# A change to a kernel

A Trainium2 kernel in raw Bass. Each change is traced through the code before it is run; then its result is given, and at the end why.

## The inputs

From the reference program:

~~~python
kernel_name = 'mk_xattn_ffn_d2_seqx_r8_12bbb5'
~~~

The reference program's inputs, by name, type and shape:

~~~text
x: float32 [4, 512, 128]
ctx_1024: float32 [4, 32, 128]
L0_xattn_ln_m_g: float32 [128]
L0_xattn_ln_m_b: float32 [128]
L0_xattn_ln_l_g: float32 [128]
L0_xattn_ln_l_b: float32 [128]
L0_xattn_Wq: float32 [128, 1024]
L0_xattn_Wkv: float32 [128, 2048]
L0_xattn_Wout: float32 [1024, 128]
L0_ffn_router_w: float32 [128, 8]
L0_ffn_router_b: float32 [8]
L0_ffn_w1: float32 [8, 128, 1024]
L0_ffn_w2: float32 [8, 512, 128]
L1_xattn_w_q: float32 [128, 128]
L1_xattn_w_kv: float32 [128, 16]
L1_xattn_w_concat: float32 [128, 128]
L1_ffn_Wr: float32 [128, 8]
L1_ffn_Wg: float32 [8, 128, 256]
L1_ffn_Wu: float32 [8, 128, 256]
L1_ffn_Wd: float32 [8, 256, 128]
~~~

## The kernel

This version passes the check below. Parts that the changes do not touch are left out, as marked.

~~~python
from contextlib import ExitStack
import concourse.bass as bass
from concourse import mybir
F32 = mybir.dt.float32
F32R = mybir.dt.float32r
I32 = mybir.dt.int32
U32 = mybir.dt.uint32
ALU = mybir.AluOpType
ACT = mybir.ActivationFunctionType
AX = mybir.AxisListType
P = 128
BANK = 512
EPS = 1e-5
class Steps:
    def __init__(self, sem, names):
        self.sem, self.names = sem, names
    def at(self, run, name):
        return self.sem, run * len(self.names) + self.names.index(name) + 1
def rounds(background, order, steps, lanes):
    for _ in range(steps):
        for job in background[:lanes]:
            try:
                name = next(job)
            except StopIteration:
                background.remove(job)
                continue
            if name is not None:
                order.append(name)
def build(nc, x, ctx, lnm_g, lnm_b, lnl_g, lnl_b, Wq, Wkv, Wout, rw, rb, w1, w2, cq, ckv, cc, Wr, Wg, Wu, Wd, out):
    B, S, D = x.shape
    M = ctx.shape[1]
    INNER = Wq.shape[1]
    DH = 64
    H = INNER // DH
    E = rw.shape[1]
    F_B = w2.shape[1]
    F_D = Wd.shape[1]
    HC = 16
    DC = D // HC
    TPB = S // P
    NT = B * TPB
    KT = S // P
    TOPS_OF = TPB + 1
    PAIRS = H // 2
    N = B * S
    ROW = D + 2
    TILES_B = (N - E) // P + E
    TILES_D = (2 * N - E) // P + E
    KNOWN = [(B - 1, B), (2, 3, B)]
    FIRST = [(0, *(-(-((w + 1) * k * S - E * (P - 1)) // P) - w for k in KNOWN[w][:-1])) for w in range(2)]
    EARLY = [FIRST[0][1], FIRST[1][1]]
    LAG = (1, 2)
    GROUP = 4
    RING = 12
    OTS = GROUP + 2
    ALL = B * PAIRS
    assert D == P and B * M == P and S == BANK and HC * M == BANK
    with ExitStack() as stack:
        def sb(name, *shape, dt=F32):
            return stack.enter_context(nc.sbuf_tensor(name, [P, *shape], dt))
        def sem(name):
            return stack.enter_context(nc.semaphore(name))
        X = sb("X", NT, D)
        NRM = sb("NRM", TPB, ROW)
        WC = sb("WC", 4, D)
        WKREP = WC[:, 3, :]
        CTX, CTXN, CT = (WC[:, i, :] for i in range(3))
        STATS = sb("STATS", B, TPB, 6)
        MV = sb("MV", B, TPB, 2)
        RSTD = sb("RSTD", B, TPB)
        NMR = sb("NMR", B, TPB)
        MINUS_HALF = sb("MINUS_HALF", TPB)
        IDENT = sb("IDENT", P)
        ONES = sb("ONES", P)
        GAINS = sb("GAINS", 4)
        GROWS = WC[0:4, 3, :]
        XT = sb("XT", S)
        CTH = sb("CTH", P, dt=F32R)
        CTL = sb("CTL", P, dt=F32R)
        CTRAW = sb("CTRAW", P)
        WOUT = sb("WOUT", PAIRS, D)
        KCH = sb("KCH", PAIRS, P, dt=F32R)
        KCF = sb("KCF", PAIRS, P)
        TOPS = sb("TOPS", TPB, 2, 2)
        TOPT = sb("TOPT", P + 16 * TPB)
        MINUS = sb("MINUS", P, dt=F32R)
        with ExitStack() as queries:
            QF = queries.enter_context(nc.sbuf_tensor("QF", [P, GROUP, S], F32))
            TOPROW = queries.enter_context(nc.sbuf_tensor("TOPROW", [P, GROUP, S], F32R))
        BIG = sb("BIG", 3, KT * INNER)
        V = BIG[:, 1:3, :].rearrange("p k (t n) -> p k t n", t=KT)
        VC = sb("VC", B, PAIRS // GROUP, P)
        PT = sb("PT", 4, KT, S)
        PTT = PT[:, :, :, :].rearrange("p a k n -> p (a k n)").rearrange("p (r t h n) -> p r t h n", r=2, t=KT, h=2)
        PTC = sb("PTC", 2, 2, S)
        WA = PT[:, 0:2, :, :].rearrange("p a k n -> p (a k n)")[:, 0:3 * INNER]
        PSUMS = sb("PSUMS", 2, 2, S)
        ROWS_F = sb("ROWS_F", GROUP + 1, 32)
        REC = sb("REC", S)
        RECS = sb("RECS", S, dt=F32R)
        SPREAD_F = PT[:, 2, 0, :].rearrange("p (a n) -> p a n", a=GROUP)
        MINUS_F = PT[:, 2, 1, 0:P]
        SPREAD = sb("SPREAD", GROUP, P, dt=F32R)
        OT = sb("OT", OTS, S)
        RW = sb("RW", 2, E)
        RB = sb("RB", E)
        RBT = RB[:, :].unsqueeze(1).broadcast_to([P, TPB, E])
        TIE = sb("TIE", TPB, E)
        ROUT = sb("ROUT", 2, 6, TPB, E)
        RSM = sb("RSM", 2, 8, TPB)
        PLACE = sb("PLACE", 2, 3, TPB, E)
        SLOT = sb("SLOT", 2, 2, TPB, dt=I32)
        RUN = sb("RUN", 2, NT + 1, E)
        LOWER = sb("LOWER", P)
        TOKEN = sb("TOKEN", 2 * NT)
        EMPTY = sb("EMPTY", ROW)
        LIST_ROWS = [E * N + TILES_B * P, E * N + TILES_D * P]
        NUMBERS = [sb(f"NUMBERS_{w}", LIST_ROWS[i] // P, dt=I32)[:, :] for i, w in enumerate("bd")]
        LIN = sb("LIN", E * NT)
        INCL = sb("INCL", E, E)
        TAB = sb("TAB", 4, E)
        ROW_OF = sb("ROW_OF", TILES_D, dt=I32)
        DONE = sb("DONE", E)
        NEXT = sb("NEXT", E)
        LINB = sb("LINB", TILES_D)
        W_OF = sb("W_OF", TILES_D, dt=I32)
        KREP = PT[:, 1, 0, 0:P]
        VREP = sb("VREP", B, DC)
        with ExitStack() as first:
            def sb1(name, *shape):
                return first.enter_context(nc.sbuf_tensor(name, [P, *shape], F32R))
            WH = sb1("WH", 3, INNER)
            WL = sb1("WL", 3, INNER)
            XTH = sb1("XTH", 2, S)
            XTL = sb1("XTL", 2, S)
            QH = sb1("QH", 2, S)
            QL = sb1("QL", 2, S)
            KH = sb1("KH", 2, S)
            KL = sb1("KL", 2, S)
        W2ALL = sb("W2ALL", E * F_B)
        SIL = sb("SIL", 3, BANK)
        XGT = sb("XGT", 3, P)
        XG = sb("XG", RING, ROW)
        PASSED = sb("PASSED", TILES_D, E)
        SHIFT = sb("SHIFT", TILES_D, E)
        HAS = sb("HAS", E, NT)
        TAB8 = sb("TAB8", E, E)
        LINROW = sb("LINROW", 2, TILES_D)
        WS = sb("WS", 4, BANK)
        YS = sb("YS", 8, P)
        CMASK = sb("CMASK", HC)
        CMASK4 = sb("CMASK4", 4)
        CTREP = PT[:, 0, 2, :].rearrange("p (b c k) -> p b c k", b=B, c=4)
        C_BUFS = PTC[:, :, :, :].rearrange("p a b n -> p (a b n)")
        KBD = C_BUFS[:, 0:B * P].rearrange("p (b h k) -> p b h k", b=B, h=4)
        TOPC = C_BUFS[:, BANK:2 * BANK].rearrange("p (t c n) -> p t c n", t=TPB, c=4)
        TOPROWC = C_BUFS[:, 2 * BANK:3 * BANK]
        MINUSC = C_BUFS[:, 3 * BANK:3 * BANK + P]
        VBD = C_BUFS[:, 3 * BANK + P:3 * BANK + P + B * 32].rearrange("p (b n) -> p b n", b=B)
        SUMBD = C_BUFS[:, 3 * BANK + P + B * 32:3 * BANK + P + (B + 1) * 32]
        PSUM = stack.enter_context(nc.psum_tensor("PSUM", [P, 8, BANK], F32))
        W1G, W1U = BIG[:, 0, :], BIG[:, 1, :]
        WGUALL = BIG[:, 0, :]
        WDALL = BIG[:, 1, 0:E * 2 * F_D]
        INTS = [PSUMS[:, 0, i, 0:E * NT].bitcast(I32) for i in range(2)]
        TOKEN_INTS = PSUMS[:, 0, 0, E * NT:E * NT + NT].bitcast(I32)
        NORMS = [BIG[:, 2, i * TPB * ROW:(i + 1) * TPB * ROW] for i in range(2 * B - 1)]
        NORM = [NORMS[b].rearrange("p (t n) -> p t n", t=TPB) for b in range(B)]
        NORM2 = [NORMS[B + b].rearrange("p (t n) -> p t n", t=TPB) for b in range(B - 1)] + [NRM[:, :, :]]
        FEAT = [OT[:, b, :] for b in range(B)]
        QT = [NORMS[b][:, 0:S] for b in range(B)]
        OC = PSUMS[:, :, 0, :]
        def dram(name, rows, width):
            return nc.dram_tensor(name, [rows, width], F32, kind="Internal").ap()
        LIST = [dram("lists_b", E * N + TILES_B * P, ROW), dram("lists_d", E * N + TILES_D * P, ROW)]
        RES = [dram("results_b", N + LIST_ROWS[0], D), dram("results_d", 2 * N + LIST_ROWS[1], D)]
# ... lines 177 to 181 left out
        s_gt, s_gk = sem("gains_turned"), sem("gains_kept")
        ld_w1, ld_w2, ld_d1, ld_d2 = (sem(f"ld_{n}") for n in ("w1", "w2", "d1", "d2"))
        cleared = [sem("cleared_b"), sem("cleared_d")]
        s_sent = [[sem(f"rows_{w}{i}") for i in "01"] for w in "bd"]
        s_x = [sem(f"list_tile_{i}") for i in range(8)]
        s_y = [sem(f"result_rows_{i}") for i in range(8)]
        s_back = [[sem(f"back_b{b}") for b in range(B)], [sem(f"back_d{b}") for b in range(B)]]
        s_stored = sem("stored")
        CONST = Steps(sem("consts"), ["ident0", "ident", "half", "ones", "empty", "numbers", "topt", "minus0", "rows0", "spread0",
                                      "minus1", "minus2", "rows1", "rows", "rows_c0", "rows_c1", "rows_c", "iota2", "iota1",
                                      "spread1", "spread", "tie", "lower", "incl0", "incl", "run", "next"])
        s_lin = sem("lin")
        s_jp = sem("jp")
        runs = ["ctx", ("a", 0)]
        for b in range(B):
            runs += [("a", b + 1)] * (b + 1 < B) + [("r0", b - 1)] * (b > 0)
        runs += [("r0", B - 1)]
        RUN_OF = {name: i for i, name in enumerate(runs)}
        LN = Steps(sem("ln"), ["stats", "aggr"])
        LNP = Steps(sem("ln_pool"), ["eps", "less", "rstd", "bias"])
        s_nrm = sem("normed")
        LNB = [Steps(sem(f"ln_{b}"), ["stats", "aggr"]) for b in range(B)]
        LNBP = [Steps(sem(f"ln_pool_{b}"), ["eps", "less", "rstd", "bias"]) for b in range(B)]
# ... lines 205 to 209 left out
        TURN_OF = {name: i + 1 for i, name in enumerate(turns)}
        s_tr = sem("lane_turned")
        CTD = Steps(sem("ctx_dve"), ["ct", "low", "raw"])
        s_cth = sem("ctx_high")
        XTD = Steps(sem("features_dve"), ["feat", "low"])
# ... lines 215 to 223 left out
        s_topt, s_toprow = sem("max_turned"), sem("max_rows")
# ... lines 225 to 241 left out
        TABLES = Steps(sem("tables"), ["has", "used", "mul", "shift", "incl", "incl2", "passed", "moved", "row", "row_of",
                                       "exp", "w_of"])
        EARLY_TABLES = Steps(sem("early_tables"), ["has", "used", "mul", "shift", "incl", "incl2", "passed", "moved", "row",
                                                   "row_of", "exp", "w_of", "done", "next", "base"])
        MID_TABLES = Steps(sem("mid_tables"), EARLY_TABLES.names)
# ... lines 247 to 251 left out
        CMASKS = Steps(sem("masks"), ["one", "from", "head", "topc", "minus0", "minus1", "minus2", "minus3", "minus4"])
        CD = Steps(sem("kv_dve"), ["wk", "ctrep", "krep", "vrep", "mask4"])
        CP = Steps(sem("kv_pe"), ["k", "v"])
        s_kb, s_vb = sem("kb"), sem("vb")
        s_taken = [sem("taken_b"), sem("taken_d")]
        CPP = [Steps(sem(f"c_pe{b}"), ["turn", "q", "top", "topturn", "scores", "sums", "pv", "made"]) for b in range(B)]
        CPA = [Steps(sem(f"c_act{b}"), ["feat", "q", "toprow", "exp0", "exp1"]) for b in range(B)]
        CPD = [Steps(sem(f"c_dve{b}"), ["top0", "top1", "rec", "normed"]) for b in range(B)]
        s_cadd = sem("c_added")
        TAKES_BANKS = {"values", "context_values", "qk", "top", "max_turn", "scores", "context_scores", "context_sums", "spread", "out", "a_turn", "r0_turn", "r0_logits", "r0_run"}
        ITERATION = (
# ... lines 263 to 265 left out
        def put(i, at, name, a):
            beside[i].setdefault(at, []).append((name, a))
# ... lines 268 to 323 left out
        last = 2 * B - 1
        for at in ITERATION:
# ... lines 326 to 339 left out
        order_a, place, out_at, sums_at = [], 0, {}, {}
# ... lines 341 to 354 left out
        SCORED = {step: i + 1 for i, step in enumerate(scored)}
        def scores_of(i):
            return SCORED["scores", (i, KT - 1)]
        def context_of(g):
            return SCORED["context_scores", g]
# ... lines 360 to 367 left out
        def rows_done(which, b):
            return s_sent[which][b % 2], 16 * TPB * (which + 1) * (b // 2 + 1)
        def over_e(v):
            return v.unsqueeze(2).broadcast_to([P, TPB, E])
        def stage(which):
            FF, tiles = (F_B, TILES_B) if which == 0 else (F_D, TILES_D)
            return FF, tiles, 0 if which == 0 else TILES_B
        HIDT = WS
        def tables_of(which, j):
            level = FIRST[which].index(j)
            steps = (EARLY_TABLES, MID_TABLES)[level] if level < len(FIRST[which]) - 1 else TABLES
            return steps, which if steps is not MID_TABLES else 0
        def table_made(which, j, name):
            steps, run = tables_of(which, j)
            return steps.at(run, name)
        def tile_banks(which, j):
            if which == 0:
                return (3 if j == 1 else 7, (2, 0)[j % 2], (6, 5)[j % 2]) if j < EARLY[0] else (6 + j % 2, (2, 0)[j % 2], 4 + j % 2)
            return (6, 5)[j] if j < 2 else 7, j % 3, (6, 3)[j % 2], 4 + j % 2
        def fetched(g):
            return s_x[g % 8], 16 * (g // 8 + 1)
        def scattered(g):
            return s_y[g % 8], 16 * (g // 8 + 1)
# ... lines 391 to 429 left out
            def gates_of(first, end):
                sp.dma_start(W1G.rearrange("p (e n) -> p e n", e=E)[:, first:end, :],
                             w1[first:end, :, 0:F_B].rearrange("e p n -> p e n")).then_inc(ld_w1, 16)
# ... lines 433 to 473 left out
        def pool_program(pool):
            pool.memset(IDENT[:, :], 0.0).then_inc(CONST.sem, 1)
            pool.wait_ge(*CONST.at(0, "ident0"))
            pool.affine_select(out=IDENT[:, :], in_=IDENT[:, :], compare_op=ALU.not_equal, fill=1.0, base=0,
                               pattern=[[-1, P]], channel_multiplier=1).then_inc(CONST.sem, 1)
            pool.memset(MINUS_HALF[:, :], -0.5).then_inc(CONST.sem, 1)
            pool.memset(ONES[:, :], 1.0).then_inc(CONST.sem, 1)
            pool.memset(EMPTY[:, :], 0.0).then_inc(CONST.sem, 1)
            for which in range(2):
                last = pool.iota(NUMBERS[which], [[P, LIST_ROWS[which] // P]], base=(which + 1) * N, channel_multiplier=1)
            last.then_inc(CONST.sem, 1)
            pool.wait_ge(*CONST.at(0, "half"))
            def constants():
                pool.memset(TOPT[:, :], 0.0).then_inc(CONST.sem, 1)
                pool.memset(MINUS_F, 0.0).then_inc(CONST.sem, 1)
                pool.memset(ROWS_F[:, :, :], 1.0).then_inc(CONST.sem, 1)
                pool.memset(SPREAD_F, 0.0).then_inc(CONST.sem, 1)
                for k in range(2):
                    pool.wait_ge(*CONST.at(0, f"minus{k}"))
                    pool.affine_select(out=MINUS_F, in_=MINUS_F, compare_op=ALU.not_equal, fill=-1.0, base=-64 * k,
                                       pattern=[[0, P]], channel_multiplier=1).then_inc(CONST.sem, 1)
                pool.wait_ge(*CONST.at(0, "rows0"))
                pool.memset(ROWS_F[:, 0:GROUP, 0:GROUP], 0.0).then_inc(CONST.sem, 1)
                pool.wait_ge(*CONST.at(0, "rows1"))
                for p in range(GROUP):
                    last = pool.memset(ROWS_F[:, p, p:p + 1], 1.0)
                last.then_inc(CONST.sem, 1)
                pool.memset(ROWS_F[:, GROUP, 0:GROUP], 1.0).then_inc(CONST.sem, 1)
                pool.wait_ge(*CONST.at(0, "rows_c0"))
                pool.affine_select(out=ROWS_F[:, GROUP, 0:GROUP], in_=ROWS_F[:, GROUP, 0:GROUP], compare_op=ALU.is_ge, fill=0.0,
                                   base=0, pattern=[[-M, GROUP]], channel_multiplier=1).then_inc(CONST.sem, 1)
                pool.wait_ge(*CONST.at(0, "rows_c1"))
                pool.affine_select(out=ROWS_F[:, GROUP, 0:GROUP], in_=ROWS_F[:, GROUP, 0:GROUP], compare_op=ALU.is_ge, fill=0.0,
                                   base=M - 1, pattern=[[M, GROUP]], channel_multiplier=-1).then_inc(CONST.sem, 1)
                pool.iota(TOKEN_INTS, [[S, B], [1, TPB]], base=0, channel_multiplier=TPB).then_inc(CONST.sem, 1)
                pool.iota(INTS[1][:, :], [[P, E * NT]], base=0, channel_multiplier=0).then_inc(CONST.sem, 1)
                for k in range(2):
                    pool.wait_ge(*CONST.at(0, f"spread{k}"))
# ... lines 512 to 521 left out
                pool.affine_select(out=LOWER[:, :], in_=ONES[:, :], compare_op=ALU.is_gt, fill=0.0, base=0, pattern=[[1, P]],
                                   channel_multiplier=-1).then_inc(CONST.sem, 1)
                pool.memset(INCL[:, :, :], 1.0).then_inc(CONST.sem, 1)
                pool.wait_ge(*CONST.at(0, "incl0"))
                pool.affine_select(out=INCL[:, :, :], in_=INCL[:, :, :], compare_op=ALU.is_ge, fill=0.0, base=0,
                                   pattern=[[1, E], [-1, E]], channel_multiplier=0).then_inc(CONST.sem, 1)
                for which in range(2):
                    for i in range(E):
# ... lines 530 to 532 left out
            def scale_and_bias(lane, made, normed, run, j, n, twice=False):
# ... lines 534 to 544 left out
                pool.tensor_tensor(NMR[:, j, 0:n], NMR[:, j, 0:n], RSTD[:, j, 0:n], ALU.mult).then_inc(made.sem, 1)
            def send(which, b, rows, parts):
                for k, t in parts:
                    pool.indirect_dma_start(
                        LIST[which], bass.IndirectOffsetOnAxis(ap=SLOT[:, b % 2, k, t:t + 1].bitcast(U32), axis=0),
                        rows[k][:, t, :], None).then_inc(s_sent[which][b % 2], 16)
            def scatter(which, j):
                g = stage(which)[2] + j
                pool.wait_ge(s_ysc, g + 1)
                pool.indirect_dma_start(
                    RES[which], bass.IndirectOffsetOnAxis(ap=XG[:, g % RING, D:D + 1].bitcast(U32), axis=0),
                    YS[:, g % 8, :], None).then_inc(s_y[g % 8], 16)
# ... lines 557 to 559 left out
            for name, a, place, banks in order_a:
# ... lines 561 to 579 left out
                elif name == "masks":
# ... lines 581 to 583 left out
                    pool.affine_select(out=CMASK[:, :], in_=CMASK[:, :], compare_op=ALU.is_ge, fill=0.0, base=0,
                                       pattern=[[-DC, HC]], channel_multiplier=1).then_inc(CMASKS.sem, 1)
                    pool.wait_ge(*CMASKS.at(0, "from"))
                    pool.affine_select(out=CMASK[:, :], in_=CMASK[:, :], compare_op=ALU.is_ge, fill=0.0, base=DC - 1,
                                       pattern=[[DC, HC]], channel_multiplier=-1).then_inc(CMASKS.sem, 1)
                    pool.wait_ge(s_rows, ALL // 2)
                    pool.wait_ge(s_bc, 4 * (2 * B - 1) + 2)
                    pool.memset(TOPC, 0.0).then_inc(CMASKS.sem, 1)
                    pool.memset(MINUSC, 0.0).then_inc(CMASKS.sem, 1)
                    for c in range(4):
                        pool.wait_ge(*CMASKS.at(0, f"minus{c}"))
                        pool.affine_select(out=MINUSC.rearrange("p (h k) -> p h k", h=4), in_=MINUSC.rearrange("p (h k) -> p h k", h=4),
                                           compare_op=ALU.not_equal, fill=-1.0, base=-32 * c, pattern=[[-1, 4], [0, M]],
                                           channel_multiplier=1).then_inc(CMASKS.sem, 1)
                    pool.tensor_copy(SUMBD.rearrange("p (h d) -> p h d", h=4),
                                     ROWS_F[:, GROUP, 0:4].unsqueeze(2).broadcast_to([P, 4, DC])).then_inc(s_vb, 1)
# ... lines 600 to 625 left out
        def scalar_program(act):
            def normalise(run, j, src, dst, n, made=LNP, normed=s_nrm):
                act.wait_ge(*made.at(run, "bias"))
                for t in range(n):
                    last = act.activation(dst(t), src(t), ACT.Identity, scale=RSTD[:, j, t:t + 1], bias=NMR[:, j, t:t + 1])
                last.then_inc(normed, 1)
            def x_of(b):
                return lambda t: X[:, b * TPB + t, :]
            def nrm(t):
                return NRM[:, t, 0:D]
            normalise(RUN_OF["ctx"], 1, lambda t: CTX, lambda t: CTXN, 1)
            def round_weights(w, ld):
                act.wait_ge(ld, 16)
                act.activation(WH[:, w, :], WA[:, w * INNER:(w + 1) * INNER], ACT.Copy).then_inc(s_wh, 1)
            def round_context_keys(part):
                act.wait_ge(s_kc, part + 1)
                act.activation(KCH[:, part * GROUP:(part + 1) * GROUP, :].rearrange("p n m -> p (n m)"), PSUM[:, 7 - part, :],
                               ACT.Copy).then_inc(s_kch, 1)
            def keep_weights(j):
                if j in (0, EARLY[0]):
                    act.wait_ge(*(TABLES if j else EARLY_TABLES).at(0, "w_of"))
                if j == 0:
                    act.wait_ge(ld_w1, 48)
                if j >= 2:
                    act.wait_ge(s_gu, j - 1)
                at = act.value_load(W_OF[0:1, j:j + 1], min_val=0, max_val=(E - 1) * BANK)
                act.activation(WS[:, 2 * (j % 2):2 * (j % 2) + 2, :], BIG[:, 0:2, bass.ds(at, BANK)], ACT.Copy).then_inc(s_ws, 1)
            def silu(which, j):
                FF, n_tiles, before = stage(which)
                g = before + j
                act.wait_ge(s_gu, g + 1)
                if which == 0 and j >= 3 or which == 1 and j < 3:
                    act.wait_ge(s_dn, g - 2)
                act.activation(SIL[:, g % 3, 0:FF], PSUM[:, tile_banks(which, j)[1], 0:FF], ACT.Silu).then_inc(s_sil, 1)
            def keep_hidden(j):
                g = TILES_B + j
                act.wait_ge(s_th, j + 1)
                act.activation(HIDT[:, j % 4, 0:F_D], PSUM[:, tile_banks(1, j)[3], 0:F_D], ACT.Copy).then_inc(s_ht, 1)
            def experts(which, first):
                n_tiles = stage(which)[1]
                if which == 0:
                    keep_weights(first)
                    keep_weights(first + 1)
                for j in range(first, n_tiles + which):
                    if j < n_tiles:
                        silu(which, j)
                    if which == 0 and j + 2 < n_tiles:
                        keep_weights(j + 2)
                    if which == 1 and j > first:
                        keep_hidden(j - 1)
            round_weights(1, ld_wk)
            act.wait_ge(*CTD.at(0, "ct"))
            act.activation(CTH[:, :], CT, ACT.Copy).then_inc(s_cth, 1)
            round_weights(0, ld_wq)
            normalise(RUN_OF["a", 0], 0, x_of(0), nrm, TPB)
            def split_features(b):
                k = b % 2
                act.wait_ge(*XTD.at(b, "feat"))
                if b >= 2:
                    act.wait_ge(s_qk, (b - 1) * PAIRS)
                    act.wait_ge(s_vp, (b - 1) * KT)
                act.activation(XTH[:, k, :], XT[:, :], ACT.Copy).then_inc(s_xth, 1)
            round_context_keys(0)
            split_features(0)
            round_weights(2, ld_wv)
            act.wait_ge(*CONST.at(0, "minus2"))
            act.activation(MINUS[:, :], MINUS_F, ACT.Copy).then_inc(s_const_r, 1)
            for name, a, place, banks in order_a:
                if name == "values":
# ... lines 695 to 698 left out
                    act.activation(V[:, b % 2, kt, :].rearrange("p (a n) -> p a n", a=2), PSUM[:, place:place + 2, :],
                                   ACT.Copy).then_inc(s_v, 1)
                elif name == "context_values":
                    act.wait_ge(s_vctx, 1)
                    act.activation(VC[:, :, :, :].rearrange("p (a b) g n -> p a (b g n)", a=2), PSUM[:, place:place + 2, :],
                                   ACT.Copy).then_inc(s_vc, 1)
                elif name == "context_keys":
                    round_context_keys(a)
                elif name == "spread_rounded":
                    act.wait_ge(*CONST.at(0, "spread"))
                    act.activation(SPREAD[:, :, :], SPREAD_F, ACT.Copy).then_inc(s_const_r, 1)
                elif name == "qk":
                    act.wait_ge(s_qk, a + 1)
                    if a >= 2:
                        act.wait_ge(s_sc, scores_of(a - 2))
                    act.activation(QH[:, a % 2, :], PSUM[:, place, :], ACT.Copy).then_inc(s_qkh, 1)
                    act.activation(KH[:, a % 2, :], PSUM[:, place + 1, :], ACT.Copy).then_inc(s_qkh, 1)
                    if a >= GROUP:
                        act.wait_ge(s_sc, context_of(a // GROUP - 1))
                    act.activation(QF[:, a % GROUP, :], PSUM[:, place, :], ACT.Copy).then_inc(s_qkh, 1)
                elif name == "max_turn":
                    act.wait_ge(s_topt, a + 1)
                    if a >= GROUP:
                        act.wait_ge(s_sc, context_of(a // GROUP - 1))
                    act.activation(TOPROW[:, a % GROUP, :], PSUM[:, place, :], ACT.Copy).then_inc(s_toprow, 1)
                elif name == "scores":
                    i, kt = a
                    act.wait_ge(s_sc, SCORED[name, a])
                    if i >= 2 and kt == 0:
                        act.wait_ge(s_pv, i - 1)
                        act.wait_ge(s_ps, 3 * (i - 1))
                    if i < 2 and kt == 0:
                        act.wait_ge(s_wl, 3)
                    if i == 1 and kt == 0:
                        act.wait_ge(s_const_r, 2)
                    act.activation(PTT[:, i % 2, kt], PSUM[:, place:place + 2, :], ACT.Exp, scale=DH ** -0.5).then_inc(s_exp, 1)
                elif name == "context_scores":
                    act.wait_ge(s_sc, context_of(a))
                    if a >= 2:
                        act.wait_ge(s_bc, 4 * (a - 2) + 2)
                        act.wait_ge(s_rows, GROUP // 2 * (a - 1))
                    act.activation(PTC[:, a % 2], PSUM[:, place:place + 2, :], ACT.Exp, scale=DH ** -0.5).then_inc(s_exp, 1)
                elif name == "pv" and a[1] == KT - 1:
                    i = a[0]
                    act.wait_ge(s_pv, i + 1)
                    if i >= OTS:
                        act.wait_ge(s_out, (i - OTS) // GROUP + 1)
                    act.activation(OT[:, i % OTS, :], PSUM[:, 6, :], ACT.Copy).then_inc(s_ot, 1)
                elif name == "one_over" and a[1] == 0:
                    g = a[0]
                    act.wait_ge(s_rows, GROUP // 2 * (g + 1))
                    if g:
                        act.wait_ge(s_recl, g)
                    act.activation(REC[0:64, :], PSUM[0:64, 7, :], ACT.Copy).then_inc(s_half, 1)
                elif name == "one_over" and a[1] == 3:
                    g = a[0]
                    act.wait_ge(s_rec, 4 * (g + 1))
                    if g:
                        act.wait_ge(s_bc, 4 * g)
                    act.activation(RECS[0:64, :], REC[0:64, :], ACT.Copy).then_inc(s_rech, 1)
                elif name == "a_split":
                    split_features(a)
# ... lines 761 to 778 left out
            for name, a in order_c:
                if name == "c_norm":
                    normalise(0, a, x_of(a), lambda t: NORM[a][:, t, 0:D], TPB, LNBP[a], s_nrmb[a])
                elif name == "c_feat":
                    act.wait_ge(*CPP[a].at(0, "turn"))
                    act.activation(FEAT[a], PSUM[:, 6, :], ACT.Copy).then_inc(CPA[a].sem, 1)
                elif name == "c_q":
                    act.wait_ge(*CPP[a].at(0, "q"))
                    act.activation(QT[a], PSUM[:, 6, :], ACT.Copy).then_inc(CPA[a].sem, 1)
                elif name == "c_topturn":
                    act.wait_ge(*CPP[a].at(0, "topturn"))
                    if a:
                        act.wait_ge(*CPP[a - 1].at(0, "scores"))
                    act.activation(TOPROWC, PSUM[:, 6, :], ACT.Copy).then_inc(CPA[a].sem, 1)
                elif name == "c_scores":
                    act.wait_ge(*CPP[a].at(0, "scores"))
                    if a >= 2:
                        act.wait_ge(*CPP[a - 2].at(0, "pv"))
                    for k in range(2):
                        act.activation(PT[:, 2 + a % 2, 2 * k:2 * k + 2, :], PSUM[:, 2 * k:2 * k + 2, :], ACT.Exp,
                                       scale=DC ** -0.5).then_inc(CPA[a].sem, 1)
                elif name == "r_norm":
                    normalise(1, a, x_of(a), lambda t: NORM[a][:, t, 0:D], TPB, LNBP[a], s_nrmb[a])
                elif name == "r_turn":
                    act.wait_ge(*RP1[a].at(0, "turn"))
                    act.activation(FEAT[a], PSUM[:, 7, :], ACT.Copy).then_inc(RA1[a].sem, 1)
                    act.wait_ge(s_nrmb[a], 2)
                    act.activation(NORM2[a][:, :, 0:D], NORM[a][:, :, 0:D], ACT.Copy)
                    act.wait_ge(s_jp, 1)
                    act.activation(NORM[a][:, :, D].bitcast(I32), TOKEN[:, a * TPB:(a + 1) * TPB], ACT.Copy)
                    act.activation(NORM2[a][:, :, D].bitcast(I32), TOKEN[:, NT + a * TPB:NT + (a + 1) * TPB], ACT.Copy).then_inc(s_copied, 1)
                elif name == "r_rest":
                    act.wait_ge(*RD1[a].at(0, "diff"))
                    act.activation(RSM[:, a % 2, 3], RSM[:, a % 2, 2], ACT.Exp).then_inc(RA1[a].sem, 1)
            experts(1, 0)
        def vector_program(dve):
            def x_of(b):
                return lambda t: X[:, b * TPB + t, :]
            def features(b, bank):
                dve.wait_ge(s_tr, TURN_OF["a", b])
                dve.wait_ge(s_gk, 1)
                if b > 0:
                    dve.wait_ge(s_xth, b)
                    dve.wait_ge(*XTD.at(b - 1, "low"))
                if b > 2:
                    dve.wait_ge(*RP0.at(b - 3, "logits"))
                dve.tensor_scalar(XT[:, :], PSUM[:, bank, :], GAINS[:, 0:1], GAINS[:, 1:2], ALU.mult, ALU.add).then_inc(XTD.sem, 1)
            def split_features(b):
                k = b % 2
                dve.wait_ge(s_xth, b + 1)
                dve.wait_ge(*XTD.at(b, "feat"))
                dve.tensor_tensor(XTL[:, k, :], XT[:, :], XTH[:, k, :].bitcast(F32), ALU.subtract).then_inc(XTD.sem, 1)
            def mean_and_variance(run, j, src, n, lane=LN, normed=s_nrm):
                if run:
                    dve.wait_ge(normed, run)
                for t in range(n):
                    last = dve.bn_stats(STATS[:, j, t, :], src(t))
                last.then_inc(lane.sem, 1)
                dve.wait_ge(*lane.at(run, "stats"))
                for t in range(n):
                    last = dve.bn_aggr(MV[:, j, t, :], STATS[:, j, t, :])
                last.then_inc(lane.sem, 1)
# ... lines 841 to 846 left out
            def rest_of_weights(w, nth):
                dve.wait_ge(s_wh, nth)
                dve.tensor_tensor(WL[:, w, :], WA[:, w * INNER:(w + 1) * INNER], WH[:, w, :].bitcast(F32), ALU.subtract).then_inc(s_wl, 1)
            def keep_context_keys(part):
                dve.wait_ge(s_kch, part + 1)
                dve.tensor_copy(KCF[:, part * GROUP:(part + 1) * GROUP, :].rearrange("p n m -> p (n m)"),
                                PSUM[:, 7 - part, :]).then_inc(s_kcf, 1)
# ... lines 854 to 885 left out
                def after(name):
                    dve.wait_ge(*steps.at(run, name))
                def tell(i):
                    i.then_inc(steps.sem, 1)
# ... lines 890 to 955 left out
            def add_to_x(b, bank, made, added, before):
                xb = X[:, b * TPB:(b + 1) * TPB, :]
                dve.wait_ge(*made)
                if before:
                    dve.wait_ge(*before)
                dve.tensor_tensor(xb, xb, PSUM[:, bank, :].rearrange("p (t n) -> p t n", t=TPB), ALU.add).then_inc(added, 1)
# ... lines 962 to 972 left out
                def after(name):
                    dve.wait_ge(*steps.at(run, name))
                def tell(i):
                    i.then_inc(steps.sem, 1)
# ... lines 977 to 1037 left out
            TABLE_PARTS = ("used", "shift", "passed", "moved", "rows", "columns")
            LATER_PARTS = [(1, part) for part in (*TABLE_PARTS, "base")] + [(2, part) for part in TABLE_PARTS]
            def keep_x(which, j):
                g = stage(which)[2] + j
                dve.wait_ge(s_tx, g + 1)
                if g >= 3 and (which == 0 or j < 3):
                    dve.wait_ge(s_gu, g - 2)
                dve.tensor_copy(XGT[:, g % 3, :], PSUM[:, tile_banks(which, j)[0], 0:P]).then_inc(s_xt, 1)
            def gated(which, j):
                FF, n_tiles, before = stage(which)
                bank = tile_banks(which, j)[1]
                up = PSUM[:, bank + 1, :] if FF == BANK else PSUM[:, bank, FF:2 * FF]
                sl = SIL[:, (before + j) % 3, 0:FF]
                dve.wait_ge(s_sil, before + j + 1)
                dve.tensor_tensor(sl, sl, up, ALU.mult).then_inc(s_hid, 1)
            def scaled(which, j):
                g = stage(which)[2] + j
                dve.wait_ge(s_dn, g + 1)
                if g >= 8:
                    dve.wait_ge(*scattered(g - 8))
                dve.tensor_scalar(YS[:, g % 8, :], PSUM[:, tile_banks(which, j)[2], 0:D], XG[:, g % RING, D + 1:D + 2], None,
                                  ALU.mult).then_inc(s_ysc, 1)
# ... lines 1060 to 1072 left out
            for name, a, place, banks in order_a:
                if name == "context_kept":
                    keep_context_keys(a)
                elif name == "counters":
                    dve.wait_ge(*CONST.at(0, "iota2"))
                    dve.tensor_scalar(TOKEN[:, NT:2 * NT], TOKEN_INTS, float(N), None, ALU.add)
                    dve.tensor_copy(TOKEN[:, 0:NT], TOKEN_INTS).then_inc(s_jp, 1)
                    dve.wait_ge(*CONST.at(0, "iota1"))
                    dve.tensor_copy(LIN[:, :], INTS[1][:, :]).then_inc(s_lin, 1)
                elif name == "qk":
# ... lines 1083 to 1095 left out
                        dve.tensor_reduce(TOPS[:, :, 1, :].rearrange("p t h -> p h t"),
                                          PSUM[:, place:place + 2, 0:TPB * M].rearrange("p h (t n) -> p h t n", t=TPB),
                                          AX.X, ALU.max).then_inc(s_max, 1)
                elif name == "max_turn":
                    dve.wait_ge(s_max, TOPS_OF * (a + 1))
                    if a:
                        dve.wait_ge(s_topt, a)
                    else:
                        dve.wait_ge(*CONST.at(0, "topt"))
                    dve.tensor_reduce(TOPT[:, 0:P].rearrange("p (h n) -> p n h", h=2)[:, 0:16 * TPB:16, :],
                                      TOPS[:, :, :, :].rearrange("p t a h -> p t h a"), AX.X, ALU.max).then_inc(s_comb, 1)
                elif name == "one_over":
                    g, c = a
                    cols = slice(c * P, (c + 1) * P)
                    if c == 0:
                        dve.wait_ge(s_half, g + 1)
                        dve.tensor_tensor(REC[0:64, :], REC[0:64, :], PSUM[64:128, 7, :], ALU.add).then_inc(s_sums, 1)
                        dve.wait_ge(s_sums, g + 1)
                    dve.reciprocal(REC[0:64, cols], REC[0:64, cols]).then_inc(s_rec, 1)
# ... lines 1115 to 1180 left out
            def take_back(which, k, b):
                xb = X[:, b * TPB:(b + 1) * TPB, :]
                dve.wait_ge(s_back[k][b], 32 if which == 1 and k == 0 else 16)
                if k:
                    dve.wait_ge(s_taken[which], b + 1)
                else:
                    dve.wait_ge(*((s_add, 2 * (b + 1)) if which == 0 else (s_cadd, b + 1)))
                dve.tensor_tensor(xb, xb, PT[:, 2 * k, b, :].rearrange("p (t n) -> p t n", t=TPB), ALU.add).then_inc(s_taken[which], 1)
# ... lines 1189 to 1232 left out
        def tensor_program(pe):
            free = {i: None for i in range(8)}
            def claim(*banks):
                for bank in banks:
                    if free[bank]:
                        pe.wait_ge(*free[bank])
            def release(banks, by):
                for bank in banks:
                    free[bank] = by
            def turned(bank, src, n, done):
                claim(bank)
                for t in range(n):
                    last = pe.transpose(PSUM[:, bank, t * P:(t + 1) * P], src(t), IDENT[:, :])
                last.then_inc(done, 1)
            def three(dst, aH, aL, bH, bL):
                pe.matmul(dst, aH, bH, start=True, stop=False)
                pe.matmul(dst, aH, bL, start=False, stop=False)
                return pe.matmul(dst, aL, bH, start=False, stop=True)
            def keep_busy(bank, n):
                claim(bank)
                for _ in range(n):
                    pe.matmul(PSUM[:, bank, :], MINUS[:, :], SPREAD[:, :, :], start=True, stop=True)
            column = [{}, {}]
            def read_column(which, j):
                column[which][j] = pe.value_load(W_OF[0:1, j:j + 1], min_val=0, max_val=(E - 1) * BANK)
            def turn_x(which, j):
                g = stage(which)[2] + j
                bank = tile_banks(which, j)[0]
                pe.wait_ge(*fetched(g))
                claim(bank)
                if j in FIRST[which]:
                    pe.wait_ge(*table_made(which, j, "w_of"))
                    read_column(which, j)
                pe.transpose(PSUM[:, bank, 0:P], XG[:, g % RING, 0:D], IDENT[:, :]).then_inc(s_tx, 1)
                free[bank] = s_xt, g + 1
# ... lines 1268 to 1290 left out
            def turn_h(j):
                g = TILES_B + j
                bank = tile_banks(1, j)[3]
                pe.wait_ge(s_hid, g + 1)
                if j < 2:
                    claim(bank)
                for f in range(F_D // P):
                    last = pe.transpose(PSUM[:, bank, f * P:(f + 1) * P], SIL[:, g % 3, f * P:(f + 1) * P], IDENT[:, :])
                last.then_inc(s_th, 1)
                free[bank] = s_ht, j + 1
# ... lines 1301 to 1315 left out
            def experts(which, first):
# ... lines 1317 to 1319 left out
                for j in range(first, n_tiles + LAG[which]):
# ... lines 1321 to 1326 left out
                    if which == 1 and first < j <= n_tiles:
                        turn_h(j - 1)
            pe.wait_ge(*CONST.at(0, "ident"))
            pe.wait_ge(ld_g, 64)
            pe.transpose(PSUM[:, 4, 0:4], GROWS, IDENT[0:4, 0:4]).then_inc(s_gt, 1)
            free[4] = s_gk, 1
            pe.wait_ge(s_nrm, RUN_OF["ctx"] + 1)
# ... lines 1334 to 1338 left out
            def turn_nrm(run, bank, free_by):
                pe.wait_ge(s_nrm, run + 1)
                turned(bank, lambda t: NRM[:, t, 0:D], TPB, s_tr)
                free[bank] = free_by
            def context_keys(part):
                claim(7 - part)
                for pr in range(part * GROUP, (part + 1) * GROUP):
                    c = slice(pr * P, (pr + 1) * P)
                    last = three(PSUM[:, 7 - part, pr % GROUP * P:(pr % GROUP + 1) * P], WH[:, 1, c], WL[:, 1, c], CTH[:, :], CTL[:, :])
                last.then_inc(s_kc, 1)
                free[7 - part] = s_kcf, part + 1
# ... lines 1350 to 1354 left out
            for name, a, place, banks in order_a:
# ... lines 1356 to 1407 left out
                        for t in range(TPB):
                            for h in range(2):
                                r = slice(DH * h, DH * h + DH)
                                last = pe.matmul(PSUM[:, place + h, t * M:(t + 1) * M], QH[r, i % 2, t * P:(t + 1) * P],
                                                 KCH[r, pr, b * M:(b + 1) * M], start=True, stop=True)
                    last.then_inc(s_top, 1)
                    release(mine, (s_max, TOPS_OF * i + c + 1))
                elif name == "max_turn":
                    pe.wait_ge(s_comb, a + 1)
                    for t in range(TPB):
                        last = pe.transpose(PSUM[:, place, t * P:(t + 1) * P], TOPT[:, 16 * t:16 * t + P], IDENT[:, :])
                    last.then_inc(s_topt, 1)
                    release(mine, (s_toprow, a + 1))
                elif name == "scores":
                    i, kt = a
                    k, pr = i % 2, i % PAIRS
                    if kt == 0:
                        pe.wait_ge(s_qkl, 2 * i + 2)
                        if i == 0:
                            pe.wait_ge(s_const_r, 1)
                    for step in range(4):
                        if (kt, step) == (0, 3):
                            pe.wait_ge(s_toprow, i + 1)
                        for h in range(2):
                            r = slice(DH * h, DH * h + DH)
# ... lines 1433 to 1438 left out
                elif name == "context_scores":
# ... lines 1440 to 1444 left out
                    for step in range(2):
                        if step:
                            pe.wait_ge(s_toprow, GROUP * (a + 1))
                        for p in range(GROUP):
                            for h in range(2):
# ... lines 1450 to 1652 left out
            def _(eng):
                sync_program(eng)
            @block.gpsimd
            def _(eng):
                pool_program(eng)
            @block.scalar
            def _(eng):
                scalar_program(eng)
            @block.vector
            def _(eng):
                vector_program(eng)
            @block.tensor
            def _(eng):
                tensor_program(eng)
_INS = ['x', 'ctx_1024', 'L0_xattn_ln_m_g', 'L0_xattn_ln_m_b', 'L0_xattn_ln_l_g', 'L0_xattn_ln_l_b', 'L0_xattn_Wq',
        'L0_xattn_Wkv', 'L0_xattn_Wout', 'L0_ffn_router_w', 'L0_ffn_router_b', 'L0_ffn_w1', 'L0_ffn_w2', 'L1_xattn_w_q',
        'L1_xattn_w_kv', 'L1_xattn_w_concat', 'L1_ffn_Wr', 'L1_ffn_Wg', 'L1_ffn_Wu', 'L1_ffn_Wd']
def kernel(**inputs):
# ... lines 1671 to 1676 left out
    for name in _INS:
        a = _np.ascontiguousarray(inputs[name])
        arrays[f"in_{name}"] = a
        args.append(nc.dram_tensor(f"in_{name}", a.shape, _mybir.dt.from_np(a.dtype), kind="ExternalInput").ap())
    shape = _np.shape(inputs["x"])
    args.append(nc.dram_tensor("out_x", shape, _mybir.dt.float32, kind="ExternalOutput").ap())
# ... lines 1683 to 1685 left out
~~~

## The check

Each version is built for the chip and then run in the instruction-level simulator with its race detector on. The run must end, and the outputs must be finite and agree with the reference within bounds. A version can fail by a data race, a semaphore race, a deadlock, NaN or inf, wrong values, a read of memory that it has not written, or a refusal by the build. The simulator fills memory that was never written with NaN and refuses most reads of bytes that still belong to an earlier tile. The race detector takes semaphore waits and drains, with what follows from them, as order. Queue order serves between TensorE's matmuls and transposes, except in the row-tile case below; on another engine it does not order a compute instruction's write after an earlier compute instruction's read, whatever the distance. It also counts as data races, when nothing orders them, two engines on one PSUM bank and 32-partition quadrant, reads included; two matmuls from different row tiles of one tiling mode into one bank and quadrant; and two Pool instructions in which different Q7 cores both read or both write the same 16 partitions, the cores being counted from each operand's start partition. A wait on an engine's compute instruction covers its earlier compute instructions. Most reads of SBUF or PSUM bytes last written under another tensor's name are refused, padding included.

## Change 1, to the kernel above

~~~diff
--- before.py
+++ after.py
@@ -82,7 +82,8 @@
         KCH = sb("KCH", PAIRS, P, dt=F32R)
         KCF = sb("KCF", PAIRS, P)
         TOPS = sb("TOPS", TPB, 2, 2)
-        TOPT = sb("TOPT", P + 16 * TPB)
+        TOPT = sb("TOPT", P)
+        OWN_TILE = sb("OWN_TILE", TPB)
         MINUS = sb("MINUS", P, dt=F32R)
         with ExitStack() as queries:
             QF = queries.enter_context(nc.sbuf_tensor("QF", [P, GROUP, S], F32))
@@ -188,7 +189,7 @@
         s_back = [[sem(f"back_b{b}") for b in range(B)], [sem(f"back_d{b}") for b in range(B)]]
         s_stored = sem("stored")
         CONST = Steps(sem("consts"), ["ident0", "ident", "half", "ones", "empty", "numbers", "topt", "minus0", "rows0", "spread0",
-                                      "minus1", "minus2", "rows1", "rows", "rows_c0", "rows_c1", "rows_c", "iota2", "iota1",
+                                      "minus1", "minus2", "own", "rows1", "rows", "rows_c0", "rows_c1", "rows_c", "iota2", "iota1",
                                       "spread1", "spread", "tie", "lower", "incl0", "incl", "run", "next"])
         s_lin = sem("lin")
         s_jp = sem("jp")
@@ -488,11 +489,12 @@
                 pool.memset(MINUS_F, 0.0).then_inc(CONST.sem, 1)
                 pool.memset(ROWS_F[:, :, :], 1.0).then_inc(CONST.sem, 1)
                 pool.memset(SPREAD_F, 0.0).then_inc(CONST.sem, 1)
+                pool.wait_ge(*CONST.at(0, "spread0"))
                 for k in range(2):
-                    pool.wait_ge(*CONST.at(0, f"minus{k}"))
-                    pool.affine_select(out=MINUS_F, in_=MINUS_F, compare_op=ALU.not_equal, fill=-1.0, base=-64 * k,
-                                       pattern=[[0, P]], channel_multiplier=1).then_inc(CONST.sem, 1)
-                pool.wait_ge(*CONST.at(0, "rows0"))
+                    pool.memset(MINUS_F[DH * k:DH * k + TPB, :], -1.0).then_inc(CONST.sem, 1)
+                pool.wait_ge(*CONST.at(0, "minus2"))
+                pool.tensor_tensor(OWN_TILE[:, :], IDENT[:, 0:TPB], IDENT[:, DH:DH + TPB], ALU.add).then_inc(CONST.sem, 1)
+                pool.wait_ge(*CONST.at(0, "own"))
                 pool.memset(ROWS_F[:, 0:GROUP, 0:GROUP], 0.0).then_inc(CONST.sem, 1)
                 pool.wait_ge(*CONST.at(0, "rows1"))
                 for p in range(GROUP):
@@ -720,7 +722,12 @@
                     act.wait_ge(s_topt, a + 1)
                     if a >= GROUP:
                         act.wait_ge(s_sc, context_of(a // GROUP - 1))
-                    act.activation(TOPROW[:, a % GROUP, :], PSUM[:, place, :], ACT.Copy).then_inc(s_toprow, 1)
+                    if a == 0:
+                        act.wait_ge(*CONST.at(0, "own"))
+                    for t in range(TPB):
+                        last = act.activation(TOPROW[:, a % GROUP, t * P:(t + 1) * P], PSUM[:, place, 0:P], ACT.Copy,
+                                              scale=OWN_TILE[:, t:t + 1])
+                    last.then_inc(s_toprow, 1)
                 elif name == "scores":
                     i, kt = a
                     act.wait_ge(s_sc, SCORED[name, a])
@@ -1102,7 +1109,7 @@
                         dve.wait_ge(s_topt, a)
                     else:
                         dve.wait_ge(*CONST.at(0, "topt"))
-                    dve.tensor_reduce(TOPT[:, 0:P].rearrange("p (h n) -> p n h", h=2)[:, 0:16 * TPB:16, :],
+                    dve.tensor_reduce(TOPT[:, :].rearrange("p (h n) -> p n h", h=2)[:, 0:TPB, :],
                                       TOPS[:, :, :, :].rearrange("p t a h -> p t h a"), AX.X, ALU.max).then_inc(s_comb, 1)
                 elif name == "one_over":
                     g, c = a
@@ -1414,9 +1421,7 @@
                     release(mine, (s_max, TOPS_OF * i + c + 1))
                 elif name == "max_turn":
                     pe.wait_ge(s_comb, a + 1)
-                    for t in range(TPB):
-                        last = pe.transpose(PSUM[:, place, t * P:(t + 1) * P], TOPT[:, 16 * t:16 * t + P], IDENT[:, :])
-                    last.then_inc(s_topt, 1)
+                    pe.transpose(PSUM[:, place, 0:P], TOPT[:, :], IDENT[:, :]).then_inc(s_topt, 1)
                     release(mine, (s_toprow, a + 1))
                 elif name == "scores":
                     i, kt = a
~~~

### Trace

1. The diff, hunk by hunk.
 - `TOPT` goes from `P + 16 * TPB` = 192 floats to 128, and a new `OWN_TILE` [128, 4] is added.
 - `CONST` gains the name "own" after "minus2".
 - In `constants()`, the waits on "minus0", "minus1" and "rows0" become one on "spread0". Two `affine_select` calls on `MINUS_F` become two 4-partition memsets. A Pool `tensor_tensor` writes `OWN_TILE`, and waits on "minus2" and "own" are added.
 - ScalarE `max_turn`: one copy of 512 columns becomes four copies of PSUM columns 0:128, scaled by `OWN_TILE[:, t:t+1]`. A wait on "own" is added at `a == 0`.
 - VectorE `max_turn`: the output columns of `TOPT` change.
 - TensorE `max_turn`: four transposes become one.

2. Sizes. S = BANK = 512 gives TPB = 4, and D = P = 128. `TOPT` loses 256 bytes per partition and `OWN_TILE` needs 16, so a space sum is not needed. Does the shift upset the overlay of `QF`/`TOPROW` and `BIG`? Both groups start after `MINUS` at whatever base results, since `queries` closes before `BIG` is allocated. They move together, so their relative overlay stays as it was.

3. Values of `CONST`. Numbering the names: topt 7, minus0 8, rows0 9, spread0 10, minus1 11, minus2 12, own 13, rows1 14. The Pool increments, run by hand: IDENT memset 1, its select 2, half 3, ones 4, empty 5, last iota 6, TOPT 7, MINUS_F 8, ROWS_F 9, SPREAD_F 10, the two memsets 11 and 12, the `tensor_tensor` 13, the `ROWS_F[:, 0:GROUP, 0:GROUP]` memset 14. The new name sits exactly where the new increment occurs. Names after it shift by one together with their increments. No printed line counts on a literal value of this semaphore.

4. Pool ordering. Could the new memsets overtake the zero fill of `MINUS_F`? `pool.wait_ge(*CONST.at(0, "spread0"))` waits for 10, and the fill is 8, so it is covered. The old "rows0" wait, 9, protected the later ROWS_F write; 10 and then 13 cover it. The memsets start at partitions 0 and 64 and write 0–3 and 64–67. Counting cores from the operand's start, core 0 writes 64–67, where core 4 wrote the zero fill. The Trainium skill's GPSIMD page warns that consecutive Pool instructions are no barrier between cores, and here the wait on 10 separates them. The two memsets have disjoint partitions. Their follower waits on "minus2", so no core conflict remains.

5. `OWN_TILE`. `IDENT[:, 0:TPB]` and `IDENT[:, DH:DH + TPB]` are read by Pool, after IDENT's select at 2; the waits on 3, 10 and 12 cover it. Both inputs and the output are fp32 [128, 4] in SBUF at partition 0, which Pool may use. Element [p, t] is 1 for p = t or p = 64 + t, else 0. All 128 partitions are written under that name. Later writers: none printed.

6. `MINUS`. ScalarE waits on "minus2" before `act.activation(MINUS[:, :], MINUS_F, ACT.Copy)`. Value 12 belongs to the second memset, and a wait on an engine's compute instruction covers its earlier compute instructions, so rows 0–3 are included. `MINUS` now holds -1 in rows 0–3 and 64–67, zero elsewhere. Pool does not touch `MINUS_F` again, so the later exp write over that part of `PT` keeps its existing wait `s_const_r, 2`.

7. VectorE write. `TOPT[:, :].rearrange("p (h n) -> p n h", h=2)[:, 0:TPB, :]` has shape [128, 4, 2], and the input is [128, 4, 2, 2] reduced on its last axis: the shapes match. Tile t, head h lands in column 64h + t. Columns 4–63 and 68–127 stay zero from the memset, which "topt" = 7 orders before the first reduce. For `a` > 0, `dve.wait_ge(s_topt, a)` waits for the one transpose that read the previous contents. For a middle trip, a = 5, that wait is 5, met by the transposes of a = 0..4.

8. TensorE transpose. It waits `s_comb, a + 1` and writes `PSUM[:, place, 0:P]`: row 64h + t, column q holds the maximum for tile t, query q. TOPT has exactly 128 columns, so the operand is in bounds. `s_topt` still rises by one per `a`. PSUM columns 128:512 of that bank are no longer written here; does any reader still take them? ScalarE now reads only `0:P` on each of its four trips, so no stale column is read.

9. ScalarE copies. For t = 0, `TOPROW[.., 0:128]` gets rows 0 and 64 of the PSUM result and zero elsewhere; t = 1 keeps rows 1 and 65; t = 3 keeps rows 3 and 67. All 512 columns are written. Only the last copy increments `s_toprow`, which covers the earlier three for TensorE's `pe.wait_ge(s_toprow, i + 1)` and for the bank's release `(s_toprow, a + 1)`. Reuse of a TOPROW slot at a ≥ GROUP keeps `act.wait_ge(s_sc, context_of(a // GROUP - 1))` before all four. The first read of `OWN_TILE` is behind "own" = 13.

10. Is a pointer scale legal on `ACT.Copy`? The Trainium skill's ScalarE pages give ACTIVATE a scale that may be an immediate or a [P, 1] operand, and note separate operand handling for Copy without forbidding a pointer scale. `OWN_TILE[:, t:t+1]` is fp32 [128, 1] in SBUF. The skill does not settle the builder's rule for this function exactly, so a small risk remains.

11. The product in the scores. Before, column t·128 + q of TOPROW carried the wanted maximum in rows 0 and 64, and `MINUS` picked those rows. Now a head's rows 64h..64h+63 give -(row 64h + t) plus three terms -1·0. That is the same -max, with exact multiplications by 1 and 0. The matmul lines that use MINUS and TOPROW are left out (1433–1438 and 1450 on). The scores loop prints `r = slice(DH * h, DH * h + DH)`. The old TOPROW also held other tiles' maxima in rows such as 16, which the zeros of MINUS masked. That fits a contraction over the whole half. A one-row contraction would break now, but nothing printed points to it.

12. Can the new wait hang? Pool reaches "own" right after "minus2", with no wait on another engine between them, and ScalarE already waits on "minus2" before its loop. No cycle arises.

13. Weighing. Counts, ordering, shapes and values close on printed lines. The riskiest new access is the scaled read of `OWN_TILE` and PSUM into `TOPROW`; `act.wait_ge(*CONST.at(0, "own"))` together with `last.then_inc(s_toprow, 1)` closes it. What remains is Copy's pointer scale and the hidden matmul slices. The forecast is that the version passes.

Verdict before the run: it passes the check (chance of passing: 86 in 100).

### Result

The version passed the check. It also gave the right result on a Trainium2 chip.

## Why change 1 passed

A near version failed with a data race:

~~~text
RaceCondition: Serialization hazard (Pool instruction with Q7 core 0 writing SBUF partitions 64-79 then Pool instruction with Q7 core 4 writing SBUF partitions 64-79): the earlier instruction is Pool instruction #26 and engine Pool is only synchronized with Pool instructions through #24 when the current instruction issues; two Q7 cores both reading, or both writing, the same 16 SBUF partitions at the same time can corrupt data and hang the Pool engine (seen on trn2 hardware). Make the Pool engine wait for the earlier instruction's completion before it issues the current one.
Earlier instruction:
[cut]
~~~

From that version to this one:

~~~diff
--- before.py
+++ after.py
@@ -493,7 +493,7 @@
                 for k in range(2):
                     pool.memset(MINUS_F[DH * k:DH * k + TPB, :], -1.0).then_inc(CONST.sem, 1)
-                pool.wait_ge(*CONST.at(0, "ident"))
+                pool.wait_ge(*CONST.at(0, "minus2"))
                 pool.tensor_tensor(OWN_TILE[:, :], IDENT[:, 0:TPB], IDENT[:, DH:DH + TPB], ALU.add).then_inc(CONST.sem, 1)
-                pool.wait_ge(*CONST.at(0, "rows0"))
+                pool.wait_ge(*CONST.at(0, "own"))
                 pool.memset(ROWS_F[:, 0:GROUP, 0:GROUP], 0.0).then_inc(CONST.sem, 1)
                 pool.wait_ge(*CONST.at(0, "rows1"))
~~~

The easiest place to break is the Pool sequence that replaces the two `affine_select` calls. By the settled rule, cores are counted from each operand's start partition. So `pool.memset(MINUS_F[DH * k:DH * k + TPB, :], -1.0)` with k = 1 has core 0 writing at partition 64. Every full-height Pool write around it has core 4 there, and the tiles need not be the same.

Before it, `pool.wait_ge(*CONST.at(0, "spread0"))` (10) separates the full-height fills. After it, `pool.wait_ge(*CONST.at(0, "minus2"))` (12) holds back the `OWN_TILE` write until the second memset is complete.

The near version waited there on "ident", value 2, long since met. Its message reports core 0, then core 4, on 64-79, with the earlier instruction #26 and synchronization only through #24. That fits the k = 1 memset followed, likely, by `pool.tensor_tensor(OWN_TILE[:, :], ...)`; the pair is cut. Its later "rows0" wait (9) would not have covered that memset for the `ROWS_F` write either.

The arithmetic also holds: the four scaled copies keep rows t and 64 + t, and `MINUS` has -1 in rows 0–3 and 64–67, so one maximum plus exact zeros remains, provided the unprinted matmul contracts each half.

The trace in hindsight. The forecast was right. Step 4 decided it: it counted core 0 at partitions 64–67 against core 4 of the fill, and closed both sides with the waits at 10 and 12. The near run shows the second of these at work.

The recount agrees: "minus2" is 12, "own" 13, "rows1" 14; `TOPT` shrinks by 256 bytes and `OWN_TILE` adds 16. 

Step 13 ranked the `OWN_TILE` read as the riskiest access, while the near run broke at the Pool write that step 4 had closed. The pass, with the chip result, settles step 10's doubt about a pointer scale on `ACT.Copy`. Step 11's contraction over a whole half rested on left-out matmul lines; the right values agree with it.

To carry over. When full-height Pool operations become memsets on a few partitions starting at 64, count the Q7 cores from each operand's start, and check that a wait on completion separates each such memset from the full-height Pool writes before and after it, even into other tiles.
